# A change to a kernel

A Trainium2 kernel in Tile for eight cores. Each change is traced through the code before it is run; then its result is given, and at the end why.

## The inputs

From the reference program:

~~~python
kernel_name = 'mk_adaln_d1_jaxref_r4_69b49a'
~~~

The reference program's inputs, by name, type and shape, before any split over the cores:

~~~text
L0_attn_out: bfloat16 [4, 2048, 256]
L0_attn_Ww: bfloat16 [256, 256]
L0_attn_Wr: bfloat16 [256, 256]
L0_attn_decay: bfloat16 [4]
L0_attn_log_alpha: bfloat16 [4]
L0_ffn_w1_w: bfloat16 [1024, 256]
L0_ffn_w1_s: bfloat16 [1024]
L0_ffn_w2_w: bfloat16 [1024, 256]
L0_ffn_w2_s: bfloat16 [1024]
L0_ffn_h1_w: bfloat16 [1024, 1024]
L0_ffn_h1_s: bfloat16 [1024]
L0_ffn_h2_w: bfloat16 [1024, 1024]
L0_ffn_h2_s: bfloat16 [1024]
L0_ffn_w3_w: bfloat16 [256, 1024]
L0_ffn_w3_s: bfloat16 [256]
L0_c: bfloat16 [4, 256]
L0_wmod: bfloat16 [256, 1536]
~~~

## The kernel

This version passes the check below. Parts that the changes do not touch are left out, as marked.

~~~python
import math
import numpy as np
import ml_dtypes
import concourse.bass as bass
from concourse import mybir
from concourse.libnrt import PhysicalAddress, get_dma_mask_from_physical, logical_to_physical_core_id
BF = mybir.dt.bfloat16
F32 = mybir.dt.float32
AF = mybir.ActivationFunctionType
ALU = mybir.AluOpType
ET = mybir.EngineType
ALL8 = [list(range(8))]
NB = 4
LEVELS = (2, 4, 8, 16, 32)
def input_shard_spec():
    ab, abh = ("core_a", "core_b"), ("core_a", "core_b", "hbm")
    return {
        "L0_attn_out": (ab, None, None),
# ... lines 19 to 25 left out
        "L0_c": (ab, None),
    }
def _target(arm, r):
    ph = logical_to_physical_core_id(arm.logical - arm.logical % 8 + r, arm.node_id_4)
    pa = PhysicalAddress.from_phys(ph, node_id=arm.node_id_4)
    return dict(pid=pa.pnc, routing_id=pa.rid, dma_engine_mask=get_dma_mask_from_physical(arm.pa.phys, ph))
def _consts():
# ... lines 33 to 35 left out
    def add(name, a):
        a = np.broadcast_to(a, (128, a.shape[1])).astype(np.float32)
        off[name] = (sum(c.shape[1] for c in cols), a.shape[1])
        cols.append(a)
    add("ident", np.eye(128))
    add("hsel", (np.arange(128)[:, None] // 64 == np.arange(2)[None, :]))
    add("gt", 63.0 - p)
    add("pad", np.zeros((128, 1)))
    add("diffU", np.maximum(i - p, 0))
    add("diffL", np.maximum(p - i, 0))
    add("iota", i + 0 * p)
    add("U0", (i > p))
    add("L0", (i < p))
    add("I64", (i == p))
    add("m2L", 1.0 * (i == p) - 1.0 * ((i == p - 1) & (p % 2 == 1)))
    for s in LEVELS:
        c2 = np.array([q for q in range(64) if q % (2 * s) >= s])[None, :]
        add(f"mq{s}", -1.0 * ((c2 // (2 * s) == p // (2 * s)) & (p % (2 * s) < s)) + 1.0 * (c2 == p))
        if s < 32:
            add(f"ic{s}", 1.0 * ((i == p) & (i % (2 * s) < s)))
    return np.concatenate(cols, 1).astype(ml_dtypes.bfloat16), off
def kernel(tc, ins, outs):
# ... lines 58 to 62 left out
    V, A, P, T, SP = nc.vector, nc.scalar, nc.gpsimd, nc.tensor, nc.sync
    cnp, coff = _consts()
    cdram = nc.inline_tensor(cnp, name="ktab")
    with ExitStack() as es:
        sb = es.enter_context(tc.sbuf_pool(name="sb", bufs=1))
        wk = es.enter_context(tc.sbuf_pool(name="wk", bufs=2))
        psp = es.enter_context(tc.psum_pool(name="ps", bufs=7))
        pss = es.enter_context(tc.psum_pool(name="pss", bufs=1))
        def ps_f(shape):
            n = int(np.prod(shape[1:]))
            t = psp.tile([128, 512], F32, name="mm", tag="mm")
            return _v(t[:, 0:n], shape)
        def ps_b(shape):
            n = int(np.prod(shape[1:]))
            t = psp.tile([128, 1024], BF, name="mmb", tag="mm")
            return _v(t[:, 0:n], shape)
# ... lines 79 to 84 left out
        ct = sb.tile([128, cnp.shape[1]], BF, name="ct")
        cT = sb.tile([128, 2], BF, name="cT")
        xb = sb.tile([128, 16, 256], BF, name="xb")
        xo = sb.tile([128, 8, 256], BF, name="xo")
        wm = sb.tile([128, 2, 1536], BF, name="wm")
        Wwn = sb.tile([128, 256], BF, name="Wwn")
        Wrn = sb.tile([128, 2, 256], BF, name="Wrn")
        decb = sb.tile([128, 1], BF, name="decb")
        lab = sb.tile([128, 2], BF, name="lab")
        scb = sb.tile([128, 6], BF, name="scb")
        wAn = sb.tile([128, 512], BF, name="wAn")
        wh1n = sb.tile([128, 1024], BF, name="wh1n")
        wh2n = sb.tile([128, 1024], BF, name="wh2n")
        w3n = sb.tile([128, 2, 128], BF, name="w3n")
        xv = x_d.rearrange("(t p) c -> p t c", p=128)
        A.dma_start(out=cT[:], in_=g("c")[0].rearrange("(k p) -> p k", p=128))
        for h in range(2):
            A.dma_start(out=decb[h * 64:(h + 1) * 64, :], in_=g("attn_decay")[h:h + 1].partition_broadcast(64))
        A.dma_start(out=ct[:], in_=cdram[:, :])
# ... lines 104 to 110 left out
        SP.dma_start(out=wm[:, :, 0:512], in_=wmv[:, :, 0:512])
# ... lines 112 to 114 left out
        SP.dma_start(out=wAn[:, 0:256], in_=g("ffn_w1_w")[:, :])
        SP.dma_start(out=wAn[:, 256:512], in_=g("ffn_w2_w")[:, :])
        for j, nm in enumerate(("w1", "w2", "h1", "h2")):
            P.dma_start(out=scb[:, j:j + 1], in_=g(f"ffn_{nm}_s").rearrange("(p o) -> p o", o=1))
        P.dma_start(out=scb[:, 4:6], in_=g("ffn_w3_s").rearrange("(o p) -> p o", p=128))
        SP.dma_start(out=wh1n[:], in_=g("ffn_h1_w")[:, :])
        ldx(8, 16)
        SP.dma_start(out=wh2n[:], in_=g("ffn_h2_w")[:, :])
        SP.dma_start(out=w3n[:], in_=g("ffn_w3_w").rearrange("(o p) i -> p o i", p=128))
        SP.dma_start(out=wm[:, :, 512:1536], in_=wmv[:, :, 512:1536])
        SP.dma_start(out=Wrn[:], in_=g("attn_Wr").rearrange("(o p) i -> p o i", p=128))
        for h in range(2):
            SP.dma_start(out=lab[h * 64:(h + 1) * 64, :],
                         in_=g("attn_log_alpha").rearrange("(g h) -> h g", h=2)[h:h + 1, :].partition_broadcast(64)
                         .rearrange("b o g -> b (o g)"))
        xov = x_d.rearrange("(k q t p) c -> k q p t c", k=NB, q=2, t=2, p=128)
        for k in range(NB):
            SP.dma_start(out=xo[:, 2 * k:2 * k + 2, :],
                         in_=xov[k, bass.ds(hp_s, 1)].rearrange("q p t c -> (q p) t c"))
        def C(name):
            o, n = coff[name]
            return ct[:, o:o + n]
        ident = C("ident")
        es.enter_context(tc.manual_schedule(engines={ET.Pool, ET.PE, ET.DVE, ET.Activation}))
        hp_v = V.partition_id() % 2
        def S_(name, shape, dt=BF):
            return sb.tile(shape, dt, name=name)
        one_t = S_("one_t", [128, 1], F32)
        mh = S_("mh", [128, 8], F32)
        cf = S_("cf", [128, 2], F32)
        ce = S_("ce", [128, 2], F32)
        schl = S_("schl", [128, 2, 2])
        dec = S_("dec", [128, 4], F32)
        vec = S_("vec", [128, 2, 2], F32)
        vecn = S_("vecn", [128, 2, 2], F32)
        vec2 = S_("vec2", [128, 4], F32)
        mU = S_("mU", [128, 64], F32)
        mL = S_("mL", [128, 64], F32)
        gpT = S_("gpT", [128, 64])
        gtail = S_("gtail", [128, 2], F32)
        gCI = S_("gCI", [128, 64])
        WwT = S_("WwT", [128, 2, 128])
        rkx = S_("rkx", [128, 2049])
        tab = [S_(f"tab{k}", [128, 8, 128]) for k in range(NB)]
        Qb = [{s: S_(f"Q{s}_{k}", [128, 8, 64]) for s in LEVELS[:-1]} for k in range(2)]
        S0 = S_("S0", [128, 64])
        gat = [S_(f"gat{k}", [128, 2, 256]) for k in range(NB)]
        wA_all = S_("wA_all", [128, 8, 4, 128])
        h1_all = S_("h1_all", [128, 8, 8, 128])
        h2_all = S_("h2_all", [128, 8, 8, 128])
        w3_all = S_("w3_all", [128, 8, 256])
        obd = [nc.dram_tensor(f"obd{k}", [8, 2, 128, 256], BF) for k in range(NB - 1)]
        obuf = S_("obuf", [128, 8, 2, 256])
        st_all = S_("st_all", [128, 16, 6], F32)
        mv_all = S_("mv_all", [128, 16, 2], F32)
        rstd_all = S_("rstd_all", [128, 16], F32)
        scB = S_("scB", [128, 2, 2, 128])
        A1 = S_("A1", [128, 256])
        A0 = S_("A0", [128, 256])
        gbB = S_("gbB", [128, 256])
        mvo = S_("mvo", [128, 8, 2], F32)
        rso = S_("rso", [128, 8], F32)
        xr = S_("xr", [128, 8, 256])
        x2 = S_("x2", [128, 8, 256], F32)
        WrT = S_("WrT", [128, 2, 256])
        alf = S_("alf", [128, 2], F32)
        scf = S_("scf", [128, 6], F32)
        w3g = S_("w3g", [128, 8, 256])
        h2T = S_("h2T", [128, 2, 1024])
        st2 = S_("st2", [128, 8, 6], F32)
        mv2 = S_("mv2", [128, 8, 2], F32)
        rs2 = S_("rs2", [128, 8], F32)
        WV = [S_(f"WV{k}", [128, 8, 128]) for k in range(NB)]
        cc = es.enter_context(tc.collective(
            replica_groups=ALL8, sems=12,
            shared_outs=[wA_all[:], h1_all[:], h2_all[:], w3_all[:]] + [t[:] for t in gat] + [t.ap() for t in obd] + [obuf[:]]))
        sems = cc.sems
        cols2 = lambda ap, s: ap.rearrange("p (b two s) -> p b two s", two=2, s=s)[:, :, 1, :]
        cols1 = lambda ap, s: ap.rearrange("p (b two s) -> p b two s", two=2, s=s)[:, :, 0, :]
        half = lambda t, s, j: t[:].rearrange("p c (b two s) -> p c b two s", two=2, s=s)[:, :, :, j, :]
        pk = lambda ap, s: ap.rearrange("p (b s) -> p b s", s=s)
        pk8 = lambda ap, s: ap.rearrange("p c (b s) -> p c b s", s=s)
        H = [slice(0, 64), slice(64, 128)]
        CH = [(c, h) for c in range(8) for h in H]
        bc8 = lambda ap, n: ap.unsqueeze(1).to_broadcast([128, 8, n])
        rsq = lambda o, n: P.tensor_tensor(out=o, in0=o, in1=mh[:, 0:n], op=ALU.pow)
        ts = lambda o, i, s1, op0, s2=None, op1=None: V.tensor_scalar(
            out=o, in0=i, scalar1=s1, scalar2=s2, op0=op0, **({"op1": op1} if op1 is not None else {}))
# ... lines 203 to 397 stand in the diff
                starts.append(state["S"])
                for h in H:
# ... lines 400 to 422 stand in the diff
                i = i0 + t
                T.matmul(pw_[:, t, :], lhsT=ident, rhs=xo[:, i, :], start=True, stop=False)
                T.matmul(pw_[:, t, :], lhsT=ident, rhs=xr[:, i, :], start=False, stop=False)
# ... lines 426 to 571 stand in the diff
                    cc.remote_dma(obuf[:, r, :, :].rearrange("p t c -> p (t c)"), ot[:].rearrange("p t c -> p (t c)"),
                                  remote_sem=sems[8 + k], **_target(arm, 0))
                else:
                    cc.remote_dma(obd[k].ap()[r].rearrange("t p c -> p t c"), ot[:],
                                  remote_sem=sems[8 + k], **_target(arm, 0))
                if r == 0:
                    ob = obuf[:] if k == NB - 1 else obd[k].ap()
                    cc.wait_inc(sems[8 + k], 4 * 16 + 4 * 8, acquire=[ob])
                    for rr in range(8):
                        o0 = 512 * k + 256 * (rr % 2)
                        if k == NB - 1:
                            SP.dma_start(out=out[rr // 2, o0:o0 + 256, :].rearrange("(t p) c -> p t c", p=128),
# ... lines 584 to 631 stand in the diff
~~~

## The check

Each version is built for the chip and then run in the instruction-level simulator with its race detector on. The run must end, and the outputs must be finite and agree with the reference within bounds. A version can fail by a data race, a semaphore race, a deadlock, NaN or inf, wrong values, a read of memory that it has not written, or a refusal by the build. The simulator fills memory that was never written with NaN and refuses most reads of bytes that still belong to an earlier tile. Tile gives a tile its slot at its first write; tiles of one tag take their slots in the order in which the code first writes them, while other ready work may be reordered; a deadlock over slots is found when the kernel is built. The race detector takes semaphore waits and drains, with what follows from them, as order. Queue order serves between TensorE's matmuls and transposes, except in the row-tile case below; on another engine it does not order a compute instruction's write after an earlier compute instruction's read, whatever the distance. It also counts as data races, when nothing orders them, two engines on one PSUM bank and 32-partition quadrant, reads included; two matmuls from different row tiles of one tiling mode into one bank and quadrant; and two Pool instructions in which different Q7 cores both read or both write the same 16 partitions, the cores being counted from each operand's start partition. A wait on an engine's compute instruction covers its earlier compute instructions. Most reads of SBUF or PSUM bytes last written under another tensor's name are refused, padding included.

## Change 1, to the kernel above

~~~diff
--- before.py
+++ after.py
@@ -203,195 +203,230 @@
         tt = lambda o, a, b, op: V.tensor_tensor(out=o, in0=a, in1=b, op=op)
         MUL, ADD, SUB = ALU.mult, ALU.add, ALU.subtract
         state = {"S": S0[:]}
+        PP = 0.27
+        def y(eng, cost, needs=(), gives=None, acq=(), rel=(), par=False):
+            return eng, cost, needs, gives, acq, rel, par
         def th_setup():
-            yield [("V", .2), ("A", 1.5)], ["c"], None
+            yield y("V", .3, ["c"])
             V.memset(one_t[:], 1.0)
             V.memset(mh[:], -0.5)
             V.memset(rkx[:, 0:1], 0.0)
             V.memset(S0[:], 0.0)
             ts(dec[:, 0:1], decb[:], -1.0, MUL)
             tt(dec[:, 1:2], dec[:, 0:1], decb[:], ALU.min)
+            yield y("A", 1.5, [], "csilu")
             A.activation(ce[:], cT[:], AF.Exp, scale=-1.0)
             A.activation(dec[:, 1:2], dec[:, 1:2], AF.Exp)
-            yield [("A", 1.4), ("V", .1)], [], None
+            yield y("A", 1.4)
             A.activation(dec[:, 1:2], dec[:, 1:2], AF.Ln, bias=one_t[:])
+            yield y("V", .15)
             V.scalar_tensor_tensor(out=dec[:, 2:3], in0=decb[:], scalar=0.0, in1=dec[:, 1:2], op0=ALU.min, op1=SUB)
             ts(dec[:, 3:4], dec[:, 2:3], 64.0, MUL)
-            yield [("A", 2.3)], ["ct"], "exps"
+            yield y("A", 2.3, ["ct"])
             lng = dec[:, 2:3]
             A.activation(gtail[:, 0:1], C("gt"), AF.Exp, scale=lng)
             A.activation(gtail[:, 1:2], dec[:, 3:4], AF.Exp)
             A.activation(mL[:], C("diffL"), AF.Exp, scale=lng)
             A.activation(mU[:], C("diffU"), AF.Exp, scale=lng)
             A.activation(gpT[:], C("iota"), AF.Exp, scale=lng)
-            yield [("V", .5)], [], "tabs"
+            yield y("V", .5, [], "tabs")
             tt(mL[:], mL[:], C("L0"), MUL)
             tt(mU[:], mU[:], C("U0"), MUL)
             ts(gCI[:], C("I64"), gtail[:, 1:2], MUL)
-            yield [("A", .1)], ["lab"], "alf"
+            yield y("A", .1, ["lab"], "alf")
             A.activation(alf[:], lab[:], AF.Exp)
         def th_mod():
-            yield [("V", .5)], ["csilu"], None
+            yield y("V", .5, ["csilu"])
             ts(ce[:], ce[:], 1.0, ADD)
             V.reciprocal(ce[:], ce[:])
             tt(cf[:], cT[:], ce[:], MUL)
             V.tensor_copy(schl[:, :, 0], cf[:])
             tt(schl[:, :, 1], cf[:], schl[:, :, 0], SUB)
-            yield [("PE", .3), ("V", .4)], ["wm"], "vec"
+            yield y("PE", .3, ["wm"], acq=["mm"])
             pv = ps_f([128, 4, 2])
             for j in range(4):
                 for k in range(2):
                     T.matmul(pv[:, j, :], lhsT=wm[:, k, j * 128:(j + 1) * 128], rhs=schl[:, k, :], start=k == 0, stop=k == 1)
+            yield y("V", .4, [], "vec", rel=["mm"])
             V.tensor_reduce(out=vecn[:].rearrange("p m h -> p (m h)"), in_=pv, axis=mybir.AxisListType.X, op=ADD)
             ts(vecn[:, 1, :], vecn[:, 1, :], 1.0, ADD)
             V.tensor_copy(vec[:, :, 0:1], vecn[:, :, bass.ds(hp_v, 1)])
             V.tensor_copy(vec[:, :, 1:2], vecn[:, :, bass.ds(1 - hp_v, 1)])
-            yield [("PE", .15), ("V", .2)], ["Ww"], "WwT"
+            yield y("PE", .15, ["Ww"], acq=["mm"])
             pw = ps_b([128, 2, 128])
             for h in range(2):
                 T.transpose(pw[:, h, :], Wwn[:, h * 128:(h + 1) * 128], ident)
+            yield y("V", .2, [], "WwT", rel=["mm"])
             V.tensor_copy(WwT[:], pw)
         def th_q(k):
             for s in LEVELS[:-1]:
-                yield [("P", .55)], ["ct"], f"q{k}_{s}"
+                yield y("P", .55, ["ct"], f"q{k}_{s}")
                 P.tensor_copy(Qb[k][s][:], C(f"ic{s}").unsqueeze(1).to_broadcast([128, 8, 64]))
-        X_, ATT = {}, {}
+        def th_gc():
+            for k in range(NB):
+                yield y("P", .55, ["tabs"], f"gc{k}")
+                P.tensor_copy(tab[k][:, :, 64:128], bc8(gCI[:], 64))
+        ATT, PRE = {}, {}
         def th_prep(k):
             ts4 = range(4 * k, 4 * k + 4)
             rs = rstd_all[:, 4 * k:4 * k + 4]
             for t in ts4:
-                yield [("V", .35)], [f"x{k}"], None
+                yield y("V", .335, [f"x{k}"], par=t % 4 < 3)
                 V.bn_stats(st_all[:, t, :], xb[:, t, :])
-            yield [("V", .4)], [], None
+            yield y("V", .4)
             for t in ts4:
                 V.bn_aggr(mv_all[:, t, :], st_all[:, t, :])
             ts(rs, mv_all[:, 4 * k:4 * k + 4, 1], 1e-5, ADD)
-            yield [("P", 1.0)], [], None
+            yield y("P", 1.0)
             rsq(rs, 4)
-            yield [("V", 1.05), ("PE", .3)], [], None
+            yield y("V", 1.05, [], acq=["pre"])
             xh = wk.tile([128, 4, 256], BF, name="xh")
-            tp = ps_b([128, 2, 512])
             for t in range(4):
                 ts(xh[:, t, :], xb[:, 4 * k + t, :], mv_all[:, 4 * k + t, 0:1], SUB, rs[:, t:t + 1], MUL)
+            yield y("PE", .5, [], acq=["mm"])
+            tp = ps_b([128, 2, 512])
             for h in range(2):
                 for t in range(4):
                     T.transpose(tp[:, h, t * 128:(t + 1) * 128], xh[:, t, h * 128:(h + 1) * 128], ident)
-            yield [("V", .45), ("A", .55), ("PE", .1), ("V", .1)], ["vec"], None
+            yield y("V", .45, ["vec"], f"hT0_{k}")
             hT = wk.tile([128, 2, 512], BF, name="hT")
+            ts(hT[:, 0, :], tp[:, 0, :], vec[:, 1, 0:1], MUL, vec[:, 0, 0:1], ADD)
+            PRE[k] = (tp, hT)
+            yield y("A", .52)
             sq = wk.tile([128, 512], BF, name="sq")
-            ts(hT[:, 0, :], tp[:, 0, :], vec[:, 1, 0:1], MUL, vec[:, 0, 0:1], ADD)
             A.activation(sq[:], hT[:, 0, :], AF.Square)
+            yield y("PE", .15, [], acq=["mm"])
             pq = ps_f([128, 4, 2])
             for t in range(4):
                 T.matmul(pq[:, t, :], lhsT=sq[:, t * 128:(t + 1) * 128], rhs=C("hsel"), start=True, stop=True)
+            yield y("V", .08, rel=["mm"])
             iv = wk.tile([128, 8], F32, name="iv")
             ivh = wk.tile([128, 8], BF, name="ivh")
             ts(iv[:], pq.rearrange("p a b -> p (a b)"), 1e-24, ALU.max)
-            yield [("P", 1.65)], [], f"iv{k}"
+            yield y("P", 1.62)
             P.tensor_tensor(out=ivh[:], in0=iv[:], in1=mh[:], op=ALU.pow)
-            yield [("A", .7)], [], None
+            yield y("A", .52)
+            ivb = wk.tile([128, 8, 64], BF, name="ivb")
+            A.copy(ivb[:], ivh[:].unsqueeze(2).to_broadcast([128, 8, 64]))
+            yield y("PE", .3, [], acq=["mm"])
+            pi = ps_f([128, 512])
+            for t in range(4):
+                T.matmul(pi[:, t * 128:(t + 1) * 128], lhsT=ivb[:, 2 * t:2 * t + 2, :].rearrange("p a b -> p (a b)"),
+                         rhs=ident, start=True, stop=True)
+            yield y("V", .6, [f"rk{k - 1}"] if k else [], f"rk{k}", rel=["mm", "pre"])
+            c0 = 512 * k
+            tt(rkx[:, 1 + c0:513 + c0], hT[:, 0, :], pi, MUL)
+        def th_v(k):
+            yield y("A", .66, [f"hT0_{k}"], rel=["mm"])
+            tp, hT = PRE[k]
             A.activation(hT[:, 1, :], tp[:, 1, :], AF.Identity, scale=vec[:, 1, 1:2], bias=vec[:, 0, 1:2])
-            yield [("PE", .9), ("A", .5)], ["WwT"], f"v{k}"
+            yield y("PE", .95, ["WwT"], acq=["mm"])
             pV = ps_f([128, 8, 64])
             for c in range(8):
                 for j, h in enumerate(H):
                     for q in range(2):
                         T.matmul(pV[h, c, :], lhsT=hT[:, q, c * 64:(c + 1) * 64], rhs=WwT[:, q, j * 64:(j + 1) * 64],
                                  start=q == 0, stop=q == 1)
+            yield y("A", .5, [], f"v{k}", rel=["mm"])
             A.copy(WV[k][:, :, 64:128], pV)
-            yield [("A", .5), ("PE", .25), ("V", .6)], [f"iv{k}", f"rk{k - 1}" if k else "x0"], f"rk{k}"
-            ivb = wk.tile([128, 8, 64], BF, name="ivb")
-            A.copy(ivb[:], ivh[:].unsqueeze(2).to_broadcast([128, 8, 64]))
-            pi = ps_f([128, 512])
-            for t in range(4):
-                T.matmul(pi[:, t * 128:(t + 1) * 128], lhsT=ivb[:, 2 * t:2 * t + 2, :].rearrange("p a b -> p (a b)"),
-                         rhs=ident, start=True, stop=True)
-            c0 = 512 * k
-            tt(rkx[:, 1 + c0:513 + c0], hT[:, 0, :], pi, MUL)
         def th_side(k):
             c0 = 512 * k
-            yield [("PE", .25), ("V", .35), ("A", .5)], [f"gA{k}", "tabs", f"v{k}"], None
+            yield y("PE", PP, [f"att{k}", "tabs", f"v{k}"], acq=["mm"])
             IG = wk.tile([128, 8, 128], BF, name="IG")
             ATT[k] = {"IG": IG}
             tw = ps_b([128, 8, 64])
             for c, h in CH:
                 T.transpose(tw[h, c, :], rkx[h, c0 + 64 * c:c0 + 64 * c + 64], ident[h, h])
+            yield y("V", .33, par=True)
             ts(WV[k][:, :, 0:64], tw, -1.0, MUL)
+            yield y("A", .57, rel=["mm"])
             A.activation(IG[:, :, 64:128], tw, AF.Identity, scale=gtail[:, 0:1])
-            yield [("PE", .25), ("V", .6)], [], f"side{k}"
+            yield y("PE", PP, acq=["mm"])
             pB = ps_f([128, 8, 64])
             for c, h in CH:
                 s = c0 + 64 * c
                 T.matmul(pB[h, c, :], lhsT=rkx[h, s:s + 64], rhs=rkx[h, s + 1:s + 65], start=True, stop=True)
+            yield y("V", .6, [], f"side{k}", rel=["mm"])
             tt(IG[:, :, 0:64], pB, bc8(mU[:], 64), MUL)
         def th_tab(k):
-            yield [("P", .55)], ["tabs", f"rk{k}"], None
-            P.tensor_copy(tab[k][:, :, 64:128], bc8(gCI[:], 64))
-            yield [("P", 1.1)], [], f"tab{k}"
-            P.tensor_tensor(out=tab[k][:, :, 0:64], in0=rkx[:, 1 + 512 * k:513 + 512 * k].rearrange("p (c i) -> p c i", i=64),
-                            in1=bc8(gpT[:], 64), op=MUL)
+            yield y("V", .35, ["tabs", f"gc{k}", f"rk{k}"], f"tab{k}")
+            tt(tab[k][:, :, 0:64], rkx[:, 1 + 512 * k:513 + 512 * k].rearrange("p (c i) -> p c i", i=64), bc8(gpT[:], 64), MUL)
         def th_att(k):
             c0 = 512 * k
-            yield [("PE", .25), ("V", 1.3)], [f"rk{k}", "tabs"] + ([f"sc{k - 2}"] if k > 1 else []), f"gA{k}"
+            yield y("PE", PP, [f"rk{k}", "tabs"], f"att{k}", acq=["mm", "att"])
             pA = ps_f([128, 8, 64])
             for c, h in CH:
                 s = c0 + 64 * c
                 T.matmul(pA[h, c, :], lhsT=rkx[h, s:s + 64], rhs=rkx[h, s:s + 64], start=True, stop=True)
+            yield y("V", .6, rel=["mm"])
             N = wk.tile([128, 8, 64], BF, name="N")
-            Y = wk.tile([128, 8, 64], BF, name="Y")
+            tt(N[:], pA, bc8(mL[:], 64), MUL)
+            yield y("V", .34)
+            tt(N[:], N[:], bc8(C("I64"), 64), ADD)
+            yield y("V", .34)
             X = wk.tile([128, 8, 64], BF, name="X")
-            tt(N[:], pA, bc8(mL[:], 64), MUL)
-            tt(N[:], N[:], bc8(C("I64"), 64), ADD)
             tt(X[:], N[:], bc8(C("m2L"), 64), MUL)
-            yield [("PE", .25), ("A", .5)], [], None
+            yield y("PE", PP, acq=["mm"])
             py0 = ps_b([128, 8, 64])
             for c, h in CH:
                 T.transpose(py0[h, c, :], X[h, c, :], ident[h, h])
+            yield y("A", .48, rel=["mm"])
+            Y = wk.tile([128, 8, 64], BF, name="Y")
             A.copy(Y[:], py0)
             for s in LEVELS:
                 last = s == 32
-                yield [("PE", .25), ("V", .35)], [] if last else [f"q{k % 2}_{s}"], None
+                yield y("PE", PP, [] if last else [f"q{k % 2}_{s}"], acq=["mm"])
                 pQ = ps_f([128, 8, 32])
                 for c, h in CH:
                     T.matmul(pk(pQ[h, c, :], s), lhsT=N[h, c, :], rhs=cols2(Y[h, c, :], s), start=True, stop=True)
+                yield y("V", .335, rel=["mm"])
                 Q = wk.tile([128, 8, 32], BF, name="Qlast") if last else Qb[k % 2][s]
                 qd = pk8(Q[:], s) if last else half(Q, s, 1)
                 tt(qd, pk8(pQ, s), pk8(bc8(C(f"mq{s}"), 32), s), MUL)
-                yield [("PE", .25 if last else .5), ("A", .3 if last else .55)], [], f"inv{k}" if last else None
+                yield y("PE", PP, acq=["mm"])
                 pY = ps_f([128, 8, 32])
                 for c, h in CH:
                     rq = pk(Q[h, c, :], s) if last else cols2(Q[h, c, :], s)
                     T.matmul(pk(pY[h, c, :], s), lhsT=X[h, c, :], rhs=rq, start=True, stop=True)
-                if not last:
+                if last:
+                    yield y("A", .27, [], f"inv{k}", rel=["mm"])
+                    A.copy(half(Y, s, 1), pk8(pY, s))
+                else:
+                    yield y("A", .27, [], rel=["mm"], par=True)
+                    A.copy(half(Y, s, 1), pk8(pY, s))
+                    yield y("PE", PP, acq=["mm"])
                     pX = ps_f([128, 8, 32])
                     for c, h in CH:
                         T.matmul(pk(pX[h, c, :], s), lhsT=Q[h, c, :], rhs=cols1(X[h, c, :], s), start=True, stop=True)
-                A.copy(half(Y, s, 1), pk8(pY, s))
-                if not last:
+                    yield y("A", .27, [], rel=["mm"], par=True)
                     A.copy(half(X, s, 0), pk8(pX, s))
-            yield [("PE", .5), ("A", .5)], [f"side{k}"], None
-            PU = wk.tile([128, 8, 128], BF, name="PU")
+            PU = RM = None
             IG = ATT[k]["IG"]
             for q in range(2):
+                yield y("PE", 2 * PP, [f"inv{k}", f"side{k}"], acq=["mm"])
+                if q == 0:
+                    PU = wk.tile([128, 8, 128], BF, name="PU")
                 pp = ps_f([128, 4, 128])
                 for c in range(4):
                     for h in H:
                         T.matmul(pp[h, c, :], lhsT=Y[h, 4 * q + c, :], rhs=WV[k][h, 4 * q + c, :], start=True, stop=True)
+                yield y("VA"[1 - q], .55, [], rel=["mm"], par=q == 0)
                 (A.copy if q == 0 else V.tensor_copy)(PU[:, 4 * q:4 * q + 4, :], pp)
-            yield [("PE", .9), ("A", .5)], [f"tab{k}"], f"RM{k}"
-            RM = wk.tile([128, 8, 128], BF, name="RM")
             for q in range(2):
+                yield y("PE", 4 * PP, [f"tab{k}"], acq=["mm"])
+                if q == 0:
+                    RM = wk.tile([128, 8, 128], BF, name="RM")
                 pp = ps_f([128, 4, 128])
                 for c in range(4):
                     for h in H:
                         T.matmul(pp[h, c, :], lhsT=PU[h, 4 * q + c, 0:64], rhs=IG[h, 4 * q + c, :], start=True, stop=False)
                         T.matmul(pp[h, c, :], lhsT=ident[h, h], rhs=tab[k][h, 4 * q + c, :], start=False, stop=True)
+                yield y("VA"[1 - q], .55, [], rel=["mm"], par=q == 0)
                 (A.copy if q == 0 else V.tensor_copy)(RM[:, 4 * q:4 * q + 4, :], pp)
-            Sb = None
+            Sb = pS8 = None
             starts = []
-            pS8 = None
             for c in range(8):
-                yield [("PE", .12), ("V", .15)], [f"sc{k - 1}"] if k and not c else [], f"scan{k}" if c == 7 else None
+                yield y("PE", .15, [f"sc{k - 1}"] if k and not c else [])
                 if c == 0:
                     Sb = wk.tile([128, 8, 64], BF, name="Sb")
                     pS8 = pss.tile([128, 8, 64], F32, name="pS8")
@@ -400,23 +435,26 @@
                     T.matmul(pS8[h, c, :], lhsT=IG[h, c, 64:128], rhs=PU[h, c, 64:128], start=True, stop=False)
                 for h in H:
                     T.matmul(pS8[h, c, :], lhsT=RM[h, c, 64:128], rhs=state["S"][h, :], start=False, stop=True)
-                V.tensor_copy(Sb[:, c, :], pS8[:, c, :])
+                yield y("A", .16, [], f"sc{k}" if c == 7 else None)
+                A.copy(Sb[:, c, :], pS8[:, c, :])
                 state["S"] = Sb[:, c, :]
-            yield [("PE", .5), ("A", .5)], [], f"sc{k}"
+            yield y("PE", 2 * PP, acq=["mm"])
             pO = ps_f([128, 8, 64])
             for c, h in CH:
                 T.matmul(pO[h, c, :], lhsT=PU[h, c, 64:128], rhs=IG[h, c, 0:64], start=True, stop=False)
                 T.matmul(pO[h, c, :], lhsT=starts[c][h, :], rhs=RM[h, c, 0:64], start=False, stop=True)
+            yield y("A", .48, rel=["mm"])
             oT = wk.tile([128, 512], BF, name="oT")
             A.copy(oT[:], pO.rearrange("p c i -> p (c i)"))
-            yield [("P", 3.5)], ["wsend"], f"ex{k}"
+            yield y("P", 2.5, ["wsend"], f"ex{k}", rel=["att"])
             for arm in tc.SwitchCoreId([ET.Pool], n=128):
                 r = arm.logical % 8
                 for q in range(2):
                     cc.remote_dma(gat[k][:, r % 2, :], oT[:, q * 256:(q + 1) * 256], remote_sem=sems[4 + k],
                                   **_target(arm, r - r % 2 + q))
             cc.wait_inc(sems[4 + k], 32, acquire=[gat[k][:]])
-            yield [("PE", .95), ("V", .9), ("P", .7)], ["WrT", f"res{k}"], None
+        def th_post(k):
+            yield y("PE", 1.1, ["WrT", f"res{k}", f"ex{k}"], acq=["mm"])
             i0 = 2 * k
             pw_ = ps_f([128, 2, 256])
             for t in range(2):
@@ -426,146 +464,171 @@
                 for gq in range(2):
                     T.matmul(pw_[:, t, :], lhsT=gat[k][:, gq, t * 128:(t + 1) * 128], rhs=WrT[:, gq, :],
                              start=False, stop=gq == 1)
+            yield y("V", 1.0)
             for t in range(2):
                 V.bn_stats(st2[:, i0 + t, :], pw_[:, t, :])
+            for t in range(2):
                 V.bn_aggr(mv2[:, i0 + t, :], st2[:, i0 + t, :])
             r2 = rs2[:, i0:i0 + 2]
             ts(r2, mv2[:, i0:i0 + 2, 1], 1e-5, ADD)
+            yield y("P", .66, par=True)
+            rsq(r2, 2)
+            yield y("A", .5, rel=["mm"])
             A.copy(x2[:, i0:i0 + 2, :], pw_)
-            rsq(r2, 2)
-            yield [("V", .5), ("PE", .25), ("A", .4)], ["vec2"], f"post{k}"
-            tp = ps_b([128, 2, 256])
+            yield y("V", .6)
             xh2 = wk.tile([128, 2, 256], BF, name="xh2")
             for t in range(2):
                 i = i0 + t
                 ts(xh2[:, t, :], x2[:, i, :], mv2[:, i, 0:1], SUB, rs2[:, i:i + 1], MUL)
+            yield y("PE", .25, acq=["mm"])
+            tp = ps_b([128, 2, 256])
+            for t in range(2):
                 for h in range(2):
                     T.transpose(tp[:, h, t * 128:(t + 1) * 128], xh2[:, t, h * 128:(h + 1) * 128], ident)
+            yield y("V", .3, ["vec2"], par=True)
             ts(h2T[:, 0, k * 256:(k + 1) * 256], tp[:, 0, :], vec2[:, 2:3], MUL, vec2[:, 0:1], ADD)
+            yield y("A", .4, [], f"post{k}", rel=["mm"])
             A.activation(h2T[:, 1, k * 256:(k + 1) * 256], tp[:, 1, :], AF.Identity, scale=vec2[:, 3:4], bias=vec2[:, 1:2])
+        lst = ((wAn, 4, wA_all), (wh1n, 8, h1_all), (wh2n, 8, h2_all), (w3n, 2, w3_all))
         def th_weights():
-            yield [("V", .1), ("A", 2.0)], ["wts"], None
+            yield y("V", .15, ["wts"])
             V.tensor_copy(scf[:], scb[:])
             ts(scf[:, 1:2], scf[:, 1:2], 0.5, MUL)
-            for j in range(2):
-                A.activation(wAn[:, j * 256:(j + 1) * 256], wAn[:, j * 256:(j + 1) * 256], AF.Identity, scale=scf[:, j:j + 1])
-            A.activation(wh1n[:], wh1n[:], AF.Identity, scale=scf[:, 2:3])
-            lst = ((wAn, 4, wA_all), (wh1n, 8, h1_all), (wh2n, 8, h2_all), (w3n, 2, w3_all))
             for j, (src, n, dst) in enumerate(lst):
-                yield [("PE", .056 * n), ("V", .1 + .065 * n)], [], None
-                if j == 1:
-                    A.activation(wh2n[:], wh2n[:], AF.Identity, scale=scf[:, 3:4])
+                yield y("A", .12 * n)
+                if j == 0:
+                    for q in range(2):
+                        A.activation(wAn[:, q * 256:(q + 1) * 256], wAn[:, q * 256:(q + 1) * 256], AF.Identity, scale=scf[:, q:q + 1])
+                elif j < 3:
+                    A.activation(src[:], src[:], AF.Identity, scale=scf[:, j + 1:j + 2])
+                else:
                     for o in range(2):
                         A.activation(w3n[:, o, :], w3n[:, o, :], AF.Identity, scale=scf[:, 4 + o:5 + o])
+                yield y("PE", .08 * n, acq=["mm"])
                 pt = ps_b([128, n, 128])
                 s2 = src[:] if j < 3 else src[:].rearrange("p o i -> p (o i)")
                 for q in range(n):
                     T.transpose(pt[:, q, :], s2[:, q * 128:(q + 1) * 128], ident)
+                yield y("A", .07 + .107 * n, rel=["mm"])
                 snd = S_(f"snd{j}", [128, n * 128])
-                V.tensor_copy(snd[:], pt.rearrange("p a b -> p (a b)"))
-                yield [("P", .3)], [], "wsend" if j == 3 else None
+                A.copy(snd[:], pt.rearrange("p a b -> p (a b)"))
+                yield y("P", .3, [], "wsend" if j == 3 else None)
                 d = dst[:].rearrange("p r a b -> p r (a b)") if j < 3 else dst[:]
                 cc.remote_dma_broadcast_einops(d, snd[:], remote_sem=sems[j], repeat="R p f -> S p R f")
-            yield [("P", .2)], ["post0"], "wgot"
+            yield y("P", .2, ["ex0"], "wgot")
             for j, (src, n, dst) in enumerate(lst):
                 cc.wait_inc(sems[j], 16, acquire=[dst[:]])
-            yield [("V", 1.3)], ["WrT"], "w3g"
+            yield y("V", 1.3, ["WrT"], "w3g")
             tt(w3g[:], w3_all[:], bc8(gbB[:], 256), MUL)
         def th_modb():
-            yield [("PE", .5), ("V", 1.0)], ["vec", "wm2"], "vec2"
+            yield y("PE", .5, ["vec", "wm2"], acq=["mm"])
             pv2 = ps_f([128, 4, 2])
             for j in range(4):
                 for k in range(2):
                     T.matmul(pv2[:, j, :], lhsT=wm[:, k, 768 + j * 128: 896 + j * 128], rhs=schl[:, k, :],
                              start=k == 0, stop=k == 1)
+            yield y("V", .5, [], "vec2", rel=["mm"])
             V.tensor_reduce(out=vec2[:], in_=pv2, axis=mybir.AxisListType.X, op=ADD)
             ts(vec2[:, 2:4], vec2[:, 2:4], 1.0, ADD)
             V.tensor_copy(scB[:], schl[:].unsqueeze(3).to_broadcast([128, 2, 2, 128]))
-            yield [("PE", 2.0), ("A", .5)], [], None
-            pm = ps_f([128, 512])
+            kj = [(k, j) for k in range(2) for j in range(2)]
+            yield y("PE", 1.0, acq=["mm"])
             pg = ps_f([128, 512])
-            kj = [(k, j) for k in range(2) for j in range(2)]
-            for n, (k, j) in enumerate(kj):
-                T.matmul(pm, lhsT=scB[:, k, j, :], rhs=wm[:, k, 0:512], start=n == 0, stop=n == 3)
             for o, c in ((0, 512), (256, 1280)):
                 for n, (k, j) in enumerate(kj):
                     T.matmul(pg[:, o:o + 256], lhsT=scB[:, k, j, :], rhs=wm[:, k, c:c + 256], start=n == 0, stop=n == 3)
+            yield y("A", .5, rel=["mm"])
             gg2 = wk.tile([128, 512], F32, name="gg2", tag="s1")
             sgB = wk.tile([128, 512], F32, name="sgB", tag="s1")
             A.copy(gg2[:], pg)
-            yield [("V", .9)], [], None
+            yield y("V", .6)
             ts(sgB[:], gg2[:], 0.0, ALU.is_ge, 2.0, MUL)
+            yield y("V", .6)
             V.scalar_tensor_tensor(out=gg2[:], in0=gg2[:], scalar=-1.0, in1=gg2[:], op0=MUL, op1=ALU.max)
+            yield y("V", .35)
             ts(gg2[:], gg2[:], 0.25, ALU.max)
-            yield [("V", .6)], [], None
+            yield y("V", .6)
             V.scalar_tensor_tensor(out=gg2[:], in0=sgB[:], scalar=-1.0, in1=gg2[:], op0=ADD, op1=MUL)
-            yield [("V", .8)], [], None
+            yield y("PE", 1.0, acq=["mm"])
+            pm = ps_f([128, 512])
+            for n, (k, j) in enumerate(kj):
+                T.matmul(pm, lhsT=scB[:, k, j, :], rhs=wm[:, k, 0:512], start=n == 0, stop=n == 3)
+            yield y("V", .35)
             V.scalar_tensor_tensor(out=A1[:], in0=pm[:, 256:512], scalar=1.0, in1=gg2[:, 0:256], op0=ADD, op1=MUL)
+            yield y("V", .35, rel=["mm"])
             tt(A0[:], pm[:, 0:256], gg2[:, 0:256], MUL)
+            yield y("V", .2)
             V.tensor_copy(gbB[:], gg2[:, 256:512])
-            yield [("PE", .25), ("V", .7)], ["alf"], "WrT"
+            yield y("PE", .3, ["alf"], acq=["mm"])
             pr = ps_b([128, 2, 256])
             for gq in range(2):
                 for o in range(2):
                     T.transpose(pr[:, gq, o * 128:(o + 1) * 128], Wrn[:, o, gq * 128:(gq + 1) * 128], ident)
             for gq in range(2):
+                yield y("V", .35, [], "WrT" if gq else None, rel=["mm"] if gq else [])
                 V.scalar_tensor_tensor(out=WrT[:, gq, :], in0=pr[:, gq, :], scalar=alf[:, gq:gq + 1], in1=gg2[:, 0:256],
                                        op0=MUL, op1=MUL)
         def th_res(k):
-            yield [("V", .15)], [f"rk{k}", "WrT"], None
+            yield y("V", .15, [f"rk{k}", "WrT"])
             mk = mv_all[:, 4 * k:4 * k + 4, :].rearrange("p (q t) c -> p q (t c)", q=2)
             V.tensor_copy(mvo[:, 2 * k:2 * k + 2, :].rearrange("p t c -> p (t c)").unsqueeze(1), mk[:, bass.ds(hp_v, 1), :])
             rk_ = rstd_all[:, 4 * k:4 * k + 4].rearrange("p (q t) -> p q t", q=2)
             V.tensor_copy(rso[:, 2 * k:2 * k + 2].unsqueeze(1), rk_[:, bass.ds(hp_v, 1), :])
             for t in range(2 * k, 2 * k + 2):
-                yield [("V", .65)], [], f"res{k}" if t % 2 else None
+                yield y("V", .26)
                 xt = wk.tile([128, 256], BF, name="xt")
                 ts(xt[:], xo[:, t, :], mvo[:, t, 0:1], SUB, rso[:, t:t + 1], MUL)
-                tt(xt[:], xt[:], A1[:], MUL)
-                tt(xr[:, t, :], xt[:], A0[:], ADD)
+                yield y("P", .63)
+                P.tensor_tensor(out=xt[:], in0=xt[:], in1=A1[:], op=MUL)
+                yield y("P", .63, [], f"res{k}" if t % 2 else None)
+                P.tensor_tensor(out=xr[:, t, :], in0=xt[:], in1=A0[:], op=ADD)
         def th_ffn(b):
             sl_ = slice(256 * b, 256 * b + 256)
-            g0 = None
+            g0 = g1 = g2 = None
             for r in range(0, 8, 2):
-                yield [("PE", 1.05), ("A", .5), ("V", 1.2)], [f"post{b}", "wgot"] + ([f"out{b - 2}"] if b > 1 else []), None
-                if g0 is None:
-                    g0 = wk.tile([128, 8, 256], BF, name=f"g0_{b}", tag="g0")
-                    g1 = wk.tile([128, 8, 256], BF, name=f"g1_{b}", tag="g1")
                 ab = []
                 for m in range(2):
+                    yield y("FF", .53, [f"post{b}", "wgot"] + ([f"out{b - 2}"] if b > 1 else []), acq=["mm"])
+                    if g0 is None:
+                        g0 = wk.tile([128, 8, 256], BF, name=f"g0_{b}", tag="g0")
+                        g1 = wk.tile([128, 8, 256], BF, name=f"g1_{b}", tag="g1")
                     pa = ps_f([128, 2, 256])
                     ab.append(pa)
                     for j in range(2):
                         for q in range(2):
                             T.matmul(pa[:, j, :], lhsT=wA_all[:, r + j, 2 * m + q, :], rhs=h2T[:, q, sl_],
                                      start=q == 0, stop=q == 1)
-                s1 = wk.tile([128, 512], F32, name="s1", tag="s1")[:].rearrange("p (a b) -> p a b", a=2)
-                u1 = wk.tile([128, 2, 256], BF, name="u1")
-                A.activation(s1, ab[0], AF.Tanh, scale=0.5)
-                V.scalar_tensor_tensor(out=u1[:], in0=s1, scalar=1.0, in1=ab[0], op0=ADD, op1=MUL)
-                tt(g0[:, r:r + 2, :], ab[1], u1[:], MUL)
-            g2 = None
-            for w, src, li in ((h1_all, g0, 1), (h2_all, g1, 2)):
-                if li == 2:
-                    g2 = wk.tile([128, 8, 256], BF, name=f"g2_{b}", tag="g0")
-                dst = g1 if li == 1 else g2
+                SIL.setdefault(b, []).append((r, ab, g0))
+                EVT(f"sil{b}_{r}")
+            for w, li in ((h1_all, 1), (h2_all, 2)):
+                src = g0 if li == 1 else g1
                 for r in range(0, 8, 2):
                     pa = None
                     for j in range(2):
-                        yield [("PE", 1.05), ("A", .5)], [], None
-                        if j == 0:
-                            pa = ps_f([128, 2, 256])
-                        for q in range(8):
-                            T.matmul(pa[:, j, :], lhsT=w[:, r + j, q, :], rhs=src[:, q, :], start=q == 0, stop=q == 7)
-                    A.activation(dst[:, r:r + 2, :], pa, AF.Gelu)
-            yield [("PE", 2.1), ("V", .7), ("P", 1.0)], ["w3g"], f"out{b}"
+                        pre = f"sg{b}_" if li == 1 else f"ge{b}_1_"
+                        for qs in ((0, 2), (2, 4), (4, 6), (6, 8)) if r == 0 and j == 0 else ((0, 8),):
+                            yield y("FF", .1325 * (qs[1] - qs[0]), [f"{pre}{qs[1] - 2}"],
+                                    f"mm{b}_{li}_{r}" if j else None, acq=[] if j or qs[0] else ["mm"])
+                            if pa is None:
+                                pa = ps_f([128, 2, 256])
+                            if li == 2 and g2 is None:
+                                g2 = wk.tile([128, 8, 256], BF, name=f"g2_{b}", tag="g0")
+                            for q in range(*qs):
+                                T.matmul(pa[:, j, :], lhsT=w[:, r + j, q, :], rhs=src[:, q, :], start=q == 0, stop=q == 7)
+                    GEL[b, li, r] = (pa, (g1 if li == 1 else g2)[:, r:r + 2, :])
+            ot = wk.tile([128, 2, 256], BF, name="ot")
+            py = None
+            for t in range(2):
+                for qs in ((0, 2), (2, 4), (4, 6), (6, 8)) if t == 0 else ((0, 8),):
+                    yield y("FF", .1325 * (qs[1] - qs[0]), ["w3g", f"ge{b}_2_{qs[1] - 2}"], acq=[] if t or qs[0] else ["mm"])
+                    if py is None:
+                        py = ps_f([128, 2, 256])
+                    for q in range(*qs):
+                        T.matmul(py[:, t, :], lhsT=g2[:, q, t * 128:(t + 1) * 128], rhs=w3g[:, q, :], start=q == 0, stop=q == 7)
             k = b
-            ot = wk.tile([128, 2, 256], BF, name="ot")
-            py = ps_f([128, 2, 256])
-            for t in range(2):
-                for q in range(8):
-                    T.matmul(py[:, t, :], lhsT=g2[:, q, t * 128:(t + 1) * 128], rhs=w3g[:, q, :], start=q == 0, stop=q == 7)
+            yield y("V", .65, rel=["mm"])
             tt(ot[:], py, x2[:, 2 * k:2 * k + 2, :], ADD)
+            yield y("P", .6, [], f"out{b}")
             for arm in tc.SwitchCoreId([ET.Pool, ET.SP], n=128):
                 r = arm.logical % 8
                 if k == NB - 1:
@@ -584,48 +647,81 @@
                                          in_=obuf[:, rr, :, :])
                         else:
                             SP.dma_start(out=out[rr // 2, o0:o0 + 256, :], in_=ob[rr].rearrange("t p c -> (t p) c"))
-        LAT = 0.2
+        SIL, GEL = {}, {}
+        def th_silu(b):
+            for n, r in enumerate(range(0, 8, 2)):
+                yield y("A", .5, [f"sil{b}_{r}"], acq=["s1"])
+                _, ab, g0 = SIL[b][n]
+                s1 = wk.tile([128, 512], F32, name="s1", tag="s1")[:].rearrange("p (a b) -> p a b", a=2)
+                A.activation(s1, ab[0], AF.Tanh, scale=0.5)
+                yield y("V", .62, rel=["mm"])
+                u1 = wk.tile([128, 2, 256], BF, name="u1")
+                V.scalar_tensor_tensor(out=u1[:], in0=s1, scalar=1.0, in1=ab[0], op0=ADD, op1=MUL)
+                yield y("V", .6, [], f"sg{b}_{r}", rel=["mm", "s1"])
+                tt(g0[:, r:r + 2, :], ab[1], u1[:], MUL)
+        def th_gelu(b):
+            for li in (1, 2):
+                for r in range(0, 8, 2):
+                    yield y("A", .48, [f"mm{b}_{li}_{r}"], f"ge{b}_{li}_{r}", rel=["mm"])
+                    A.activation(GEL[b, li, r][1], GEL[b, li, r][0], AF.Gelu)
+        LAT, SWITCH = 0.22, 0.15
         ev = {"c": 12.0, "ct": 13.2, "x0": 13.3, "wm": 14.8, "x1": 16.5, "Ww": 17.0, "wts": 20.0, "x2": 22.5,
-              "x3": 22.5, "wm2": 27.0, "lab": 28.0, "csilu": 13.6}
-        thr, bias = [], []
-        def add(t, b):
+              "x3": 22.5, "wm2": 27.0, "lab": 28.0}
+        slots = {"mm": [0.0] * 7, "att": [0.0] * 2, "pre": [0.0] * 2, "s1": [0.0] * 2}
+        thr, prio = [], []
+        def add(t, p):
             thr.append(t)
-            bias.append(b)
-        add(th_setup(), 0.0)
-        add(th_mod(), 0.0)
+            prio.append(p)
+        add(th_setup(), -1)
+        add(th_mod(), -1)
+        add(th_gc(), 1.5)
         for k in range(NB):
-            add(th_prep(k), 0.5 * k)
-            add(th_att(k), 0.3 * k)
-            add(th_side(k), 0.3 * k + 0.15)
-            add(th_tab(k), 0.3 * k + 0.3)
+            add(th_prep(k), k - .2)
+            add(th_v(k), k - .1)
+            add(th_att(k), k)
+            add(th_side(k), k + .1)
+            add(th_tab(k), k + .2)
+            add(th_post(k), k - .5)
+            add(th_res(k), k + .5)
             if k < 2:
-                add(th_q(k), 0.3 + 0.5 * k)
-            if k == 1:
-                add(th_weights(), 0.8)
-                add(th_modb(), 1.2)
-            add(th_res(k), 1.2 + 0.3 * k)
+                add(th_q(k), k + .3)
+        add(th_weights(), 1.4)
+        add(th_modb(), 1.45)
         for b in range(NB):
-            add(th_ffn(b), 0.6 + 0.5 * b)
+            add(th_silu(b), 5 + b)
+            add(th_gelu(b), 5 + b)
+            add(th_ffn(b), 5 + b)
         ready = [0.0] * len(thr)
+        cur = [0.0]
+        def EVT(name):
+            ev[name] = cur[0]
         nxt = [next(t) for t in thr]
-        free = {}
+        free, mode, nsw = {}, None, 0
         while any(n is not None for n in nxt):
-            best = None
+            cand = []
             for i, n in enumerate(nxt):
-                if n is None or any(e not in ev for e in n[1]):
+                if n is None or any(e not in ev for e in n[2]) or any(len(slots[a]) == 0 for a in n[4]):
                     continue
-                st = max([ready[i], free.get(n[0][0][0], 0.0)] + [ev[e] for e in n[1]])
-                if best is None or st + bias[i] < best[0] - 1e-6:
-                    best = (st + bias[i], i, st)
-            _, i, t = best
-            stages, _, gives = nxt[i]
-            for e, c in stages:
-                t = max(t, free.get(e, 0.0)) + c
-                free[e] = t
-                t += LAT
-            ready[i] = t
+                eng = "PE" if n[0] == "FF" else n[0]
+                st = max([ready[i], free.get(eng, 0.0)] + [ev[e] for e in n[2]] + [min(slots[a]) for a in n[4]])
+                cand.append((st, prio[i], i, eng))
+            assert cand, [n for n in nxt if n is not None]
+            st0, _, _, eng0 = min(cand)
+            st, _, i, eng = min((c for c in cand if c[3] == eng0 and c[0] <= st0 + 0.2), key=lambda c: (c[1], c[0]))
+            what, cost, _, gives, acq, rel, par = nxt[i]
+            if eng == "PE":
+                if mode is not None and (what == "FF") != mode:
+                    cost += SWITCH
+                mode = what == "FF"
+            t = st + cost
+            free[eng] = t
+            for a in acq:
+                slots[a].remove(min(slots[a]))
+            for a in rel:
+                slots[a].append(t)
+            cur[0] = t + LAT
             if gives:
-                ev[gives] = t
+                ev[gives] = t + LAT
             nxt[i] = next(thr[i], None)
-        if False:
-            print(ev, free)
+            same = nxt[i] is not None and (nxt[i][0] == what)
+            ready[i] = st if par else t + (0.0 if same else LAT)
~~~

### Trace

1. The diff in order.
 - The yield format becomes `y(eng, cost, needs, gives, acq, rel, par)`, one engine per stage.
 - th_setup, th_mod and th_q are split, with the same ops. th_gc is new: Pool copies of `gCI` into `tab[k][:, :, 64:128]`.
 - th_prep is split, and th_v takes its `hT[:, 1]` and `pV` parts (tags xh, hT, sq, iv, ivh, ivb, mm).
 - th_side, th_tab (Pool to Vector) and th_att are split. The scan's Sb copy moves from V to A, and `sc{k}` is given earlier. th_post leaves th_att.
 - th_weights copies `snd` on A. th_modb computes `pm` later.
 - th_res: the two `[128,256]` ops on `xt` move from V to P.
 - th_ffn is split; th_silu and th_gelu are new (tags g0, g1, s1, u1).
 - The picker gains `slots` (mm 7, att 2, pre 2, s1 2), priorities and a 0.2 window.

2. Names. `SIL`, `GEL` and `EVT` are closure names bound before `nxt = [next(t) for t in thr]`, so the first resume finds them. A stage's code runs at `nxt[i] = next(thr[i], None)`, after `ev[gives]` is set and before another thread is picked. `GEL[b, li, r]` is therefore filled before th_gelu runs. This closes.

3. Do the mm tokens balance? Prep takes tp, pq and pi; it releases pq and pi, and th_v releases tp. Each th_ffn r takes two and th_silu gives two. Each h-layer `pa` is released by th_gelu, and py by the V add. In th_att every acquire is followed by a release before the next acquire. In th_modb `pr` is released once, at gq=1. The count stays at 7. Seven 2 KiB banks plus pS8 fill the 8 banks, as before.

4. pS8 has one buffer. Its next first write needs `sc{k-1}`, given at c=7 with the last A copy. Could the earlier `sc` let Sb be overwritten while pO reads it? Sb has two buffers, and att k+2 needs an "att" token, returned only at the ex stage after pO. Closed by `acq=["mm", "att"]` and `rel=["att"]`.

5. The FFN tags. `out{b-2}` lets two b be live. g0_b is dead before g2_b is first written, since every h1 matmul precedes `mm{b}_2_0`. So g0 has at most two live tiles. s1 is shared with gg2 and sgB, which take no token, but silu needs `post{b}`, hence `WrT`, emitted after gg2's last read. u1 is bounded by the s1 tokens.

6. hT is read by th_v but the "pre" release does not cover it. hT_2 comes about 4 µs or more after x2 at 22.5. th_v(0), with priority -0.1 and WwT near 17.5, is well past by then in the modelled clock. No failure follows here.

7. Operands. The new Pool ops in th_res read xt, A1 and A0 and write xt and xr, all in SBUF. A reads PSUM pS8, which is legal. th_tab's V op is all SBUF with partition start 0. Cross-engine order comes from generated semaphores. Two Pool ops on the same partitions per core (mul, then add on xt) share the same core split. The sems and wait totals, 32 on `sems[4 + k]` and `4 * 16 + 4 * 8`, are unchanged.

8. th_res. `xt = wk.tile([128, 256], BF, name="xt")` has bufs=2 and no token. The order is V `ts(xt...)` (.26), P mul (.63), P add (.63), twice per k. Before the change all three ops were on V inside one stage, so the slot was freed in V's own order. Now V and P each keep the emitted order (`manual_schedule` lists Pool and DVE). Can V allocate a third xt early?

9. All four th_res wait on `WrT`. By the listed costs th_modb runs from wm2 = 27.0: pv2, V .5, PE 1.0, A .5, V 2.15, PE 1.0, V .9, PE .3, V .7 with LAT .22 per hop. That gives WrT near 36.5 or later. prep2 starts at x2 = 22.5 with about 10 µs of chain, so rk2 falls near 33 to 36 with contention. So res0, res1 and res2 are likely to become ready together, perhaps res3 also.

10. Run from t=0 at WrT. V: res0 copy 0–.15, xt0a .15–.41. P: res0 mul .63–1.26, res0 add 1.26–1.89. V meanwhile: res1 copy and xt1a to .82, then res2 copy and xt2a to 1.23. xt2a is the third xt and takes xt0a's slot once P's res0 add is done. res0's next stage on V is ready at 2.11: xt0b, ending 2.37, ready for P at 2.59. P does res1 mul 1.89–2.52. At 2.52 the P candidates include res1 add (st 2.52, priority 1.5) and res0 mul b (st 2.59, priority .5). The window `c[0] <= st0 + 0.2` with `key=(c[1], c[0])` picks res0 mul b.

11. The real queues are then V: xt0a, xt1a, xt2a, xt0b. P: mul 0a, add 0a, mul 1a, mul 0b, add 0b, add 1a. xt0b needs a slot. xt2a holds one, and xt1a holds the other until add 1a. add 1a stands behind mul 0b on P, and mul 0b reads xt0b. That is a cycle between V and P over the slots.

12. Could a delay on V avoid it? If xt0b slips past about 2.5, P takes add 1a first and this cycle vanishes. Yet a res3a then placed before xt1b makes the same shape: xt1b would need xt2a's slot, while P prefers res1 over res2. Attention and tab stages on V can shift the times, so the cycle is likely but not certain from hand arithmetic.

13. Weighing. Tokens cover mm, att, pre and s1, but nothing bounds xt, whose readers moved to another engine while three or four th_res threads wake on one event. Step 11's cycle would be found when the kernel is built. No race, wrong value or illegal operand was found. The forecast is a deadlock over the xt slots, with a pass as the alternative if the modelled times keep only two th_res active.

Verdict before the run: it deadlocks (chance of passing: 40 in 100).

### Result

The version passed the check.

## Why change 1 passed

A near version read memory that it had not written, or went out of bounds:

~~~text
concourse.bass_interp.WorkerFailure: Worker process crashed during simulation: 1 (exit code 1), 2 (exit code 1), 3 (exit code 1), 4 (exit code 1), 5 (exit code 1), 6 (exit code 1), 7 (exit code 1), 8 (exit code 1)
Worker 1 raised RuntimeError: Attempt to read data for sbuf tensor g0_0_2047 (id: 142) accessed memory that's uninitialized
(The other workers' errors are in this exception's `raised`, and on stderr.)
~~~

From that version to this one (the hunks that bear on the fault; one other is left out):

~~~diff
--- before.py
+++ after.py
@@ -606,21 +606,24 @@
                     pa = None
                     for j in range(2):
-                        yield y("FF", 1.06, [f"sg{b}_4" if li == 1 else f"ge{b}_1_4"], f"mm{b}_{li}_{r}" if j else None,
-                                acq=[] if j else ["mm"])
-                        if j == 0:
-                            pa = ps_f([128, 2, 256])
-                        if li == 2 and g2 is None:
-                            g2 = wk.tile([128, 8, 256], BF, name=f"g2_{b}", tag="g0")
-                        for q in range(8):
-                            T.matmul(pa[:, j, :], lhsT=w[:, r + j, q, :], rhs=src[:, q, :], start=q == 0, stop=q == 7)
+                        pre = f"sg{b}_" if li == 1 else f"ge{b}_1_"
+                        for qs in ((0, 2), (2, 4), (4, 6), (6, 8)) if r == 0 and j == 0 else ((0, 8),):
+                            yield y("FF", .1325 * (qs[1] - qs[0]), [f"{pre}{qs[1] - 2}"],
+                                    f"mm{b}_{li}_{r}" if j else None, acq=[] if j or qs[0] else ["mm"])
+                            if pa is None:
+                                pa = ps_f([128, 2, 256])
+                            if li == 2 and g2 is None:
+                                g2 = wk.tile([128, 8, 256], BF, name=f"g2_{b}", tag="g0")
+                            for q in range(*qs):
+                                T.matmul(pa[:, j, :], lhsT=w[:, r + j, q, :], rhs=src[:, q, :], start=q == 0, stop=q == 7)
                     GEL[b, li, r] = (pa, (g1 if li == 1 else g2)[:, r:r + 2, :])
             ot = wk.tile([128, 2, 256], BF, name="ot")
             py = None
             for t in range(2):
-                yield y("FF", 1.06, ["w3g", f"ge{b}_2_4"], acq=[] if t else ["mm"])
-                if t == 0:
-                    py = ps_f([128, 2, 256])
-                for q in range(8):
-                    T.matmul(py[:, t, :], lhsT=g2[:, q, t * 128:(t + 1) * 128], rhs=w3g[:, q, :], start=q == 0, stop=q == 7)
+                for qs in ((0, 2), (2, 4), (4, 6), (6, 8)) if t == 0 else ((0, 8),):
+                    yield y("FF", .1325 * (qs[1] - qs[0]), ["w3g", f"ge{b}_2_{qs[1] - 2}"], acq=[] if t or qs[0] else ["mm"])
+                    if py is None:
+                        py = ps_f([128, 2, 256])
+                    for q in range(*qs):
+                        T.matmul(py[:, t, :], lhsT=g2[:, q, t * 128:(t + 1) * 128], rhs=w3g[:, q, :], start=q == 0, stop=q == 7)
             k = b
             yield y("V", .65, rel=["mm"])
~~~

The FFN could most easily have broken when its matmuls and their producers became separate threads. The picker's order is the program order: Tile can make a read wait only for a write emitted before it. `g0[:, r:r + 2, :]` is now written in th_silu, which gives `sg{b}_{r}`, while th_ffn reads `src[:, q, :]` for q 0 to 7.

The near version demanded only `sg{b}_4` for all eight q, although columns 6 and 7 come from r=6. The picker could emit the h1 matmuls before that write. Its message names `g0_0_2047`, the b=0 tile that h1 reads; of its columns only 6 and 7 are not covered by `sg{b}_4`, since th_silu emits r=0, 2 and 4 before that event is followed by any other stage.

This version needs `f"{pre}{qs[1] - 2}"`: pieces (0,2), (2,4), (4,6), (6,8) wait for events 0, 2, 4, 6, and (0,8) for 6. The same index covers g1 through `ge{b}_1_` and g2 through `ge{b}_2_`, which also stopped at 4 before; the message does not show those two failing.

In the kernel before the change, one generator emitted all g0 writes ahead of the h1 matmuls. The emission rule comes from the code and the message.

On a chip. No chip run of this version is shown, and a pass in the simulator leaves that open.

The trace in hindsight. No step matched the FFN's new needs to the columns read. Step 2 checked that names are bound, and step 5 only counted live tiles; comparing `tt(g0[:, r:r + 2, :], ...)` with `qs[1] - 2` would have found and closed the real risk.

Step 9 assumed three or four th_res wake together. It ignored that th_modb, at 1.45, is preferred to prep 2, at `k - .2` = 1.8, inside the 0.2 window. Given that premise, steps 10 and 11 recount correctly, but the passing build shows no such slot cycle was emitted. No token guards xt.

Step 4 is incomplete: `starts[0]` makes pO of block k read Sb of k-1, whose slot block k+1 reuses. The att tokens permit k and k+1 together, so there no event puts pO first, only the picker's times and priorities. Step 6 likewise closed on modelled times rather than a line. Step 1 lists th_q as split, but only the form of its yield changed.

To carry over. When a kernel's emission is split into threads ordered by named events, match each stage's needed event to the last slice its reads touch, since a read emitted before its write gets no wait.
